# A change to a kernel

A Trainium2 kernel in raw Bass for eight cores. Each change is traced through the code before it is run; then its result is given, and at the end why.

## The inputs

From the reference program:

~~~python
kernel_name = 'mk_flamingo_gated_d2_seqx_r4_a01b9a'
~~~

The reference program's inputs, by name, type and shape, before any split over the cores:

~~~text
x: float32 [4, 512, 256]
ctx_1024: float32 [4, 512, 256]
mask_BxS2_bf1: bool [4, 512]
mask_Bx1xSxS2_if1: int32 [4, 1, 512, 512]
g_xattn: float32 [2]
g_ffn: float32 [2]
L0_xattn_Wq: float32 [256, 256]
L0_xattn_bq: float32 [256]
L0_xattn_Wk: float32 [256, 256]
L0_xattn_bk: float32 [256]
L0_xattn_Wv: float32 [256, 256]
L0_xattn_bv: float32 [256]
L0_xattn_Wp: float32 [256, 256]
L0_xattn_bp: float32 [256]
L0_ffn_w1: float32 [1024, 256]
L0_ffn_b1: float32 [1024]
L0_ffn_w2: float32 [256, 1024]
L0_ffn_b2: float32 [256]
L1_xattn_W_q: float32 [256, 256]
L1_xattn_b_q: float32 [256]
L1_xattn_W_k: float32 [256, 256]
L1_xattn_b_k: float32 [256]
L1_xattn_W_v: float32 [256, 256]
L1_xattn_b_v: float32 [256]
L1_xattn_W_o: float32 [256, 256]
L1_xattn_b_o: float32 [256]
L1_ffn_w_router: float32 [8, 256]
L1_ffn_w1_stack: float32 [8, 256, 256]
L1_ffn_w2_stack: float32 [8, 256, 256]
L1_ffn_ws1: float32 [512, 256]
L1_ffn_ws2: float32 [256, 512]
~~~

## The kernel

This version passes the check below. Parts that the changes do not touch are left out, as marked.

~~~python
from contextlib import ExitStack
import numpy as np
import concourse.bass as bass
import concourse.mybir as mybir
F32 = mybir.dt.float32
F32R = mybir.dt.float32r
BF16 = mybir.dt.bfloat16
I32 = mybir.dt.int32
U32 = mybir.dt.uint32
U8 = mybir.dt.uint8
ALU = mybir.AluOpType
ACT = mybir.ActivationFunctionType
AX = mybir.AxisListType
P = 128
CORES = 8
B, S, D = 4, 512, 256
SPLIT = CORES // B
Q = S // SPLIT
QT, KT, CT = Q // P, S // P, D // P
HEADS, HD = 16, 16
STACK = 4 * HD
GROUPS = HEADS // 2
BATCHES, IN_BATCH = 4, 4
SUM_ROWS = 3 * HD
VW = HD + 1
HID = 1024
HT = HID // P
EXPERTS, EF, SF = 8, 256, 512
SHARED = SF // EF
UNITS = SHARED + EXPERTS
UT = EF // P
EPS = 1e-5
BIG = float(2 ** 100)
LOWEST = -3e38
SCALE = HD ** -0.5
PROB_SLOTS = 4
WARM_START = 9
KHI, KLO, QHI, QLO = range(4)
EARLY_UNITS = 4
STAGES = 2
POOL_PAIR = 1
ON_DVE = (("KS", 0, 0, 0), ("KS", 1, 0, 0), ("QS", 0, 0, 1), ("QS", 1, 0, 1))
C_BQ0, C_BK0, C_BQ1, C_BK1 = 0, 2, 4, 6
C_B1, C_ONES, C_G, C_IOTA, C_EXP, C_BV = 8, 16, 17, 21, 29, 31
COLS = 35
R_BO, R_B2 = (0, 1), 2
ORDER = (
# ... lines 48 to 55 left out
    "MAX.0.3.2.0 PV.0.1.3 MAX.0.3.2.1 MAX.0.3.3.0 BV.0 UP.0 SC.0.2.0 MAX.0.3.3.1 SC.0.2.1 M.0.3 SC.0.2.2 ML.0.3 SC.0.2.3 E.0.1 "
    "PV.0.2.0 PV.0.2.1 LD.units1 PV.0.2.2 PV.0.2.3 LW.v SC.0.3.0 UP.1 LW.o OF.0.0 SC.0.3.1 SC.0.3.2 PV.0.3.0 E.0.2 SC.0.3.3 "
    "op.0.1 PV.0.3.1 UP.2 PV.0.3.2 "
    "PV.0.3.3 kp.1.0.0 LD.units2 E.0.3 kp.1.0.1 KH.1.0 OF.0.1 op.0.0 OP.0.0 OP.0.1 N.1 A1 T.1 KS.1.0.0 U0.0 LD.units3 U0.1 "
    "KS.1.0.1 A2 TB "
    "D0.0 kp.1.1.0 D0.1 UP.3 V.1.0 KP.1.1 N.2 v.1.0.0 UP.4 QP.1.0 v.1.0.1 kp.1.1.1 UP.5 T.2 KH.1.1 qp.1.0 qp.1.1 QH.1.0 "
    "QS.1.0.0 QS.1.0.1 QH.1.1 KS.1.1.0 "
    "MAX.1.0.0.0 UP.6 MAX.1.0.0.1 QS.1.1.0 QS.1.1.1 MAX.1.0.1.0 MAX.1.0.1.1 MAX.1.0.2.0 MAX.1.0.2.1 QP.1.1 MAX.1.0.3.0 MAX.1.0.3.1 "
    "KS.1.1.1 MAX.1.1.0.0 M.1.0 v.1.1.0 ML.1.0 v.1.1.1 MAX.1.1.0.1 BV.1 MAX.1.1.1.0 MAX.1.1.1.1 V.1.1 "
    "SC.1.0.0 MAX.1.1.2.0 SC.1.0.1 UP.7 MAX.1.1.2.1 MAX.1.1.3.0 SC.1.0.2 MAX.1.1.3.1 PV.1.0.0 PV.1.0.1 MAX.1.2.0.0 "
    "MAX.1.2.0.1 M.1.1 UP.8 ML.1.1 LD.units4 SC.1.0.3 MAX.1.2.1.0 MAX.1.2.1.1 PV.1.0.2 MAX.1.2.2.0 PV.1.0.3 MAX.1.2.2.1 MAX.1.2.3.0 "
    "SC.1.1.0 UP.9 MAX.1.2.3.1 MAX.1.3.0.0 SC.1.1.1 MAX.1.3.0.1 PV.1.1.0 M.1.2 MAX.1.3.1.0 ML.1.2 PV.1.1.1 MAX.1.3.1.1 MAX.1.3.2.0 "
    "E.1.0 SC.1.1.2 MAX.1.3.2.1 MAX.1.3.3.0 SC.1.1.3 MAX.1.3.3.1 PV.1.1.2 SC.1.2.0 PV.1.1.3 M.1.3 SC.1.2.1 ML.1.3 SC.1.2.2 PV.1.2.0 "
    "SC.1.2.3 PV.1.2.1 E.1.1 SC.1.3.0 PV.1.2.2 SC.1.3.1 PV.1.2.3 SC.1.3.2 OF.1.0 PV.1.3.0 SC.1.3.3 PV.1.3.1 PV.1.3.2 E.1.2 "
    "PV.1.3.3 E.1.3 op.1.0 OF.1.1 op.1.1 OP.1.0 OP.1.1 N.3 T.3 "
    "U1.0 U1.1 U1.2 RT D1.0 U1.3 D1.1 GATE U1.4 D1.2 U1.5 D1.3 U1.6 D1.4 U1.7 D1.5 U1.8 D1.6 U1.9 D1.7 D1.8 D1.9 "
)
def plan_all():
    return [tuple(int(v) if v.isdigit() else v for v in step.split(".")) for step in ORDER.split()]
def regions_of(plan):
    count, uses, turn = {}, {}, {"pair": 0, "single": 0}
    def use(key, region):
        uses[key] = (region, count.get(region, 0))
        count[region] = uses[key][1] + 1
    for e in plan:
        kind = e[0]
        if kind in ("KS", "SC", "U0", "U1") or kind == "kp" and e[3] == 0:
            use(("KP", *e[1:3]) if kind == "kp" else e, "AB"[turn["pair"] % 2])
            turn["pair"] += 1
        elif kind in ("M", "E", "OF", "A1", "A2", "RT", "T", "BV"):
            use(e, "H")
        elif kind == "qp" and e[2] == 1:
            use(("QP", *e[1:3]), "H")
        elif kind in ("MAX", "QS", "op", "D0", "qp") or kind == "D1" and e[1] < UNITS - 1 or kind == "v" and e[3] == 0:
            use((kind.upper(), *e[1:3]) if kind in ("qp", "op", "v") else e, "CD"[turn["single"] % 2])
            turn["single"] += 1
        elif kind == "PV" and e[3] == 0:
            use(("O", e[1], e[2]), "G")
    return uses
def bass_flamingo(nc, d, out):
    ctx = ExitStack()
    with ctx:
        def sb(name, shape, dt=F32, stack=ctx):
            return stack.enter_context(nc.sbuf_tensor(name, shape, dt))
        def sem(name):
            return ctx.enter_context(nc.semaphore(name))
        with ExitStack() as early:
# ... lines 103 to 107 left out
            rope_q = sb("rope_q", [P, 2, 2, Q], F32, early)
            mask8 = sb("mask8", [P, S + KT + QT], U8, early)
            m_key = sb("m_key", [P, S], BF16, early)
            a2_bc = sb("a2_bc", [P, D], F32, early)
# ... lines 112 to 114 left out
        with ExitStack() as early:
            sb("under_signs", [P, 2, CT, HID], F32, early)
            rope_k = sb("rope_k", [P, 2, 2, S], F32, early)
        we_late = sb("units_late", [P, UNITS - EARLY_UNITS, 2, 2, UT * D], F32R)
        we_early = sb("units_early", [P, EARLY_UNITS, 2, 2, UT * D], F32R)
        with ExitStack() as under:
            probs = sb("probs", [P, PROB_SLOTS, 2, 2, Q], F32, under)
        with ExitStack() as under:
            hid0_hi = sb("hid0_hi", [P, HT, Q], F32R, under)
            hid0_lo = sb("hid0_lo", [P, HT, Q], F32R, under)
        hid1 = sb("hid1", [P, 2, 2, UT, Q], F32R)
        raw1 = sb("raw1", [P, 2, UT, Q])
        sq1 = sb("sq1", [P, 2, UT, Q])
        stage = [sb(f"stage{j}", [P, 2048]) for j in range(STAGES)]
        k_op = sb("k_op", [P, GROUPS, S], F32R)
        q_op = sb("q_op", [P, GROUPS, Q], F32R)
        values = sb("values", [P, KT, HEADS, VW])
        w_att = sb("w_att", [P, 4, CT, D])
        ctx_t = sb("ctx_t", [P, CT, S])
        sel = sb("sel", [P, 4, IN_BATCH, P], F32R)
        consts = sb("consts", [P, 2 * P + COLS])
        ident, swap, cols = consts[:, 0:P], consts[:, P:2 * P], consts[:, 2 * P:]
        ident_b = sb("ident_b", [P, P], BF16)
        ones = sb("ones", [P, P])
        rows = sb("rows", [P, 3, D])
        key_bias = sb("key_bias", [P, KT])
        m_add_q = sb("m_add_q", [P, QT, S], BF16)
        m_add_k = sb("m_add_k", [P, KT, Q], BF16)
        x = sb("x_tok", [P, QT, D])
        xn = sb("xn", [P, QT, D])
# ... lines 145 to 171 left out
        hot = sb("hot", [P, 2, EXPERTS])
        gate = sb("gate", [P, QT, UNITS])
        def unit(e):
            return we_early[:, e] if e < EARLY_UNITS else we_late[:, e - EARLY_UNITS]
        ps = ctx.enter_context(nc.psum_tensor("ps", [P, 8, S], F32))
        VIEW = {"A": ps[:, 0:2, :], "B": ps[:, 2:4, :], "C": ps[:, 4, :], "D": ps[:, 5, :],
                "G": ps[:, 6, 0:Q], "H": ps[:, 7, :]}
        region_full = {r: sem(f"region_full_{r}") for r in VIEW}
        region_free = {r: sem(f"region_free_{r}") for r in VIEW}
        plan = plan_all()
        uses = regions_of(plan)
        def wait_full(eng, key):
            eng.wait_ge(region_full[uses[key][0]], uses[key][1] + 1)
        def wait_free(eng, key):
            eng.wait_ge(region_free[uses[key][0]], uses[key][1] + 1)
        def filled(ins, key):
            ins.then_inc(region_full[uses[key][0]], 1)
        def drained(ins, key):
            ins.then_inc(region_free[uses[key][0]], 1)
        def view(key):
            return VIEW[uses[key][0]]
        def unit_rows(e, t):
            return VIEW["HG"[t]][:, 0:D] if e == UNITS - 1 else view(("D1", e))[:, t * D:(t + 1) * D]
        x_in, ctx_in, mask_in = sem("x_in"), sem("ctx_in"), sem("mask_in")
        cols_in, rows_in, rt_in = sem("cols_in"), sem("rows_in"), sem("rt_in")
        tabk_in, tabq_in = sem("tabk_in"), sem("tabq_in")
        w_in = {w: sem(f"w{w}_in") for w in "kqvo"}
        W = {w: j for j, w in enumerate("kqvo")}
        stage_in = [sem(f"stage_in{j}") for j in range(STAGES)]
        stage_free = [sem(f"stage_free{j}") for j in range(STAGES)]
        mrow_in = [sem(f"mrow_in{j}") for j in range(2)]
        out_done = sem("out_done")
        warm_ok, sel_zero, g_zero = sem("warm_ok"), sem("sel_zero"), sem("g_zero")
        sel_ok, v_ones, ident_b_ok = sem("sel_ok"), sem("v_ones"), sem("ident_b_ok")
        tanh_ok, gates_ok, key_ok = sem("tanh_ok"), sem("gates_ok"), sem("key_ok")
        stats_ok = sem("stats_ok")
# ... lines 208 to 211 left out
        qp_ok, qsin_ok = sem("qp_ok"), sem("qsin_ok")
        mhi_ok = sem("mhi_ok")
        pv_done = sem("pv_done")
        signs_ok, sizes_ok, masks_ok = sem("signs_ok"), sem("sizes_ok"), sem("masks_ok")
        thi_ok, tlo_ok = sem("thi_ok"), sem("tlo_ok")
        gelu_ok, h0_hi_ok, h0_ok, h0_pool_ok = (sem(n) for n in ("gelu_ok", "h0_hi_ok", "h0_ok", "h0_pool_ok"))
        u0_half, table_ok = sem("u0_half"), sem("table_ok")
        kcos_ok, qcos_ok = sem("kcos_ok"), sem("qcos_ok")
        unit_ok, unit_hi_ok = sem("unit_ok"), sem("unit_hi_ok")
        last_ok, h1_last_ok = sem("last_ok"), sem("h1_last_ok")
        sq_ok, h1_hi_ok, h1_ok = sem("sq_ok"), sem("h1_hi_ok"), sem("h1_ok")
        diff_ok, exp_ok, gate_done = sem("diff_ok"), sem("exp_ok"), sem("gate_done")
        dve_chain, pool_chain = sem("dve_chain"), sem("pool_chain")
        LOADS = ["w1T", "w2T", "masks"] + [f"units{j}" for j in range(UNITS // 2)]
        def staged(name):
            n = LOADS.index(name)
            return stage[n % STAGES], stage_in[n % STAGES], n
        def stage_count(n):
            return sum(32 if LOADS[m] == "masks" else 16 for m in range(n % STAGES, n + 1, STAGES))
        def wait_staged(eng, name):
            _, s, n = staged(name)
            eng.wait_ge(s, stage_count(n))
        block = ctx.enter_context(nc.Block())
        @block.sync
        def _(sp):
            def load(dst, src, s):
                sp.dma_start(dst, src).then_inc(s, 16)
            def weight(l, w):
                load(w_att[:, W[w]], d[f"l{l}_w{w}"].rearrange("(k p) n -> p k n", p=P), w_in[w])
# ... lines 241 to 269 left out
            for e in plan:
# ... lines 271 to 280 left out
                elif e[0] == "LW":
                    w = e[1]
                    wait_full(sp, {"k": ("KP", 0, 1), "q": ("QP", 0, 1), "v": ("V", 0, 1), "o": ("OP", 0, 1)}[w])
                    weight(1, w)
                elif e[0] == "LD":
# ... lines 286 to 291 left out
        def _(pe):
            def before(key):
                region, n = uses[key]
                if n:
                    pe.wait_ge(region_free[region], n)
                return VIEW[region]
            def keys(l, ft, c):
                key = ("KP", l, ft)
                if c == 0:
                    before(key)
                    pe.wait_ge(ctx_in, 16)
                    pe.wait_ge(w_in["k"], 16 * (l + 1))
                mm = pe.matmul(view(key)[:, 0, :], w_att[:, W["k"], c, ft * P:(ft + 1) * P], ctx_t[:, c, :], start=(c == 0), stop=(c == CT - 1))
                if c == CT - 1:
                    if l:
                        filled(mm, key)
                    else:
                        mm.then_inc(kp_ok, 1)
            def queries(l, ft):
                key = ("QP", l, ft)
                wait_free(pe, ("T", 2 * l))
                before(key)
                pe.wait_ge(w_in["q"], 16 * (l + 1))
                for c in range(CT):
                    mm = pe.matmul(view(key)[:, 0:Q], w_att[:, W["q"], c, ft * P:(ft + 1) * P], xnT[:, c, :], start=(c == 0), stop=(c == CT - 1))
                if l:
                    filled(mm, key)
                else:
                    mm.then_inc(qp_ok, 1)
            def swapped_keys(l, ft):
                pe.wait_ge(cols_in, 16)
                pe.wait_ge(ksin_ok, ft + 1)
                filled(pe.matmul(view(("KP", l, ft))[:, 1, :], swap, rope_k[:, ft, 1, :], start=True, stop=True), ("KP", l, ft))
            def swapped_queries(l, ft):
                pe.wait_ge(cols_in, 16)
                pe.wait_ge(qcos_ok, ft + 1)
                pe.wait_ge(qsin_ok, ft + 1)
                filled(pe.matmul(view(("QP", l, ft))[:, Q:2 * Q], swap, rope_q[:, ft, 1, :], start=True, stop=True), ("QP", l, ft))
            def stack_keys(l, ft, half):
                key = ("KS", l, ft, half)
                o = before(key)
                pe.wait_ge(klo_ok, 2 * l + ft + 1)
                for j in range(2):
                    i = 2 * half + j
                    pe.matmul(o[:, j, :], sel[:, KHI, i, :], k_hi[:, :], start=True, stop=False)
                    mm = pe.matmul(o[:, j, :], sel[:, KLO, i, :], k_lo[:, :], start=False, stop=True)
                filled(mm, key)
            def stack_queries(l, ft, half):
                key = ("QS", l, ft, half)
                o = before(key).rearrange("p (h n) -> p h n", h=2)
                pe.wait_ge(qlo_ok, 2 * l + ft + 1)
                for j in range(2):
                    i = 2 * half + j
                    pe.matmul(o[:, j, :], sel[:, QHI, i, :], q_hi[:, :], start=True, stop=False)
                    mm = pe.matmul(o[:, j, :], sel[:, QLO, i, :], q_lo[:, :], start=False, stop=True)
                filled(mm, key)
            def value_rows(l, half, j):
                key = ("V", l, half)
                if j == 0:
                    before(key)
                    pe.wait_ge(w_in["v"], 16 * (l + 1))
                    pe.wait_ge(ctx_in, 16)
                t = KT // 2 * half + j
                for c in range(CT):
                    mm = pe.matmul(view(key)[:, j * D:(j + 1) * D], ctx_t[:, c, t * P:(t + 1) * P], w_att[:, W["v"], c, :], start=(c == 0), stop=(c == CT - 1))
                if j == KT // 2 - 1:
                    filled(mm, key)
            def head(b, i):
                g, a = divmod(i, 2)
                return slice(STACK * a, STACK * (a + 1)), a, 2 * b + g
            def max_scores(l, b, i, t):
                key = ("MAX", l, b, i, t)
                half, _, g = head(b, i)
                o = before(key)
                if i == 0 and t == 0:
                    wait_free(pe, ("KS", l, b // 2, b % 2))
                    wait_free(pe, ("QS", l, b // 2, b % 2))
                filled(pe.matmul(o, q_op[half, g, t * P:(t + 1) * P], k_op[half, g, :], start=True, stop=True), key)
            def max_rows(l, b):
                o = before(("M", l, b))
                for i in range(IN_BATCH):
                    for t in range(QT):
                        wait_free(pe, ("MAX", l, b, i, t))
                n = IN_BATCH * QT
                filled(pe.transpose(o[0:n, 0:P], max_q[:, l, n * b:n * (b + 1)], ident[:, :]), ("M", l, b))
            def scores(l, b, kt):
                key = ("SC", l, b, kt)
                o = before(key)
                n = BATCHES * l + b
                if l:
                    if b == 0 and kt == 0:
                        pe.wait_ge(masks_ok, 1)
                    for bank in range(2):
                        pe.matmul(o[:, bank, :].rearrange("p (h n) -> p h n", h=2), ident_b[:, :],
                                  m_add_k[:, kt, :].unsqueeze(1).to_broadcast([P, 2, Q]), start=True, stop=False)
                if kt == 0:
                    pe.wait_ge(mrow_in[n % 2], 32 * (n // 2 + 1))
                for i in range(IN_BATCH):
                    half, a, g = head(b, i)
                    mm = pe.matmul(o[:, a, (i // 2) * Q:(i // 2 + 1) * Q], k_op[half, g, kt * P:(kt + 1) * P],
                                   q_op[half, g, :], start=(l == 0), stop=(l == 0 or i >= 2))
                filled(mm, key)
            def weighted_values(l, b, kt):
                s = BATCHES * KT * l + KT * b + kt
                key = ("O", l, b)
                if kt == 0:
                    before(key)
                    pe.wait_ge(v_ones, 1)
                if b == 0 and kt in (0, KT // 2):
                    wait_free(pe, ("V", l, 2 * kt // KT))
                o = view(key)
                wait_free(pe, ("SC", l, b, kt))
                for i in range(IN_BATCH):
                    mm = pe.matmul(o[32 * i:32 * i + VW, :], values[:, kt, IN_BATCH * b + i, :], probs[:, s % PROB_SLOTS, i % 2, i // 2, :],
                                   start=(kt == 0), stop=(kt == KT - 1))
                mm.then_inc(pv_done, 1)
            def transposed(key, src):
                o = before(key)
                for j, a in enumerate(src):
                    mm = pe.transpose(o[:, j * P:(j + 1) * P], a, ident[:, :])
                filled(mm, key)
            def out_rows(l, t, c):
                key = ("OP", l, t)
                if c == 0:
                    before(key)
                    pe.wait_ge(pre_ok, 2 * l + 1)
                    pe.matmul(view(key)[:, 0:D], ident, x[:, t, :], start=True, stop=False)
                wait_free(pe, ("OF", l, c))
                pe.wait_ge(w_in["o"], 16 * (l + 1))
                mm = pe.matmul(view(key)[:, 0:D], o_feat[:, c, t * P:(t + 1) * P], w_att[:, W["o"], c, :], start=False, stop=(c == CT - 1))
                if c == CT - 1:
                    filled(mm, key)
            def up0(j):
                o = before(("U0", j)).rearrange("p b (h n) -> p (b h) n", h=2)
# ... lines 426 to 454 left out
            HI_LO = ((0, 0), (0, 1), (1, 0))
            def up1(e):
# ... lines 457 to 460 left out
                for j, (a, b) in enumerate(((0, 0), (1, 0), (0, 1))):
                    for f in range(UT):
                        for c in range(CT):
                            if e == 0 and f == 0 and c == 0 and b:
                                pe.wait_ge(tlo_ok, 1)
                            mm = pe.matmul(o[:, 0, f * Q:(f + 1) * Q], unit(e)[:, a, 0, c * EF + f * P:c * EF + (f + 1) * P],
                                           (xT_hi, xT_lo)[b][:, c, :], start=(f == 0 and c == 0 and j == 0), stop=(f == UT - 1 and c == CT - 1 and j == 2))
                filled(mm, ("U1", e))
            def down1(e):
                before(("D1", e))
                pe.wait_ge(h1_ok, e + 1)
                for t in range(QT):
                    for f in range(UT):
                        for j, (a, b) in enumerate(HI_LO):
                            mm = pe.matmul(unit_rows(e, t), hid1[:, b, e % 2, f, t * P:(t + 1) * P],
                                           unit(e)[:, a, 1, f * D:(f + 1) * D], start=(f == 0 and j == 0), stop=(f == UT - 1 and j == 2))
                filled(mm, ("D1", e))
            def last_down1():
                e = UNITS - 1
                wait_free(pe, ("RT",))
                pe.wait_ge(h1_hi_ok, UNITS)
                for b in range(2):
                    if b:
                        pe.wait_ge(h1_last_ok, 1)
                    for t in range(QT):
                        for a in range(2 - b):
                            for f in range(UT):
                                mm = pe.matmul(unit_rows(e, t), hid1[:, b, e % 2, f, t * P:(t + 1) * P],
                                               unit(e)[:, a, 1, f * D:(f + 1) * D], start=(b == a == f == 0), stop=(b == 1 and f == UT - 1))
                        if b:
                            mm.then_inc(last_ok, 1)
            def route():
                o = before(("RT",))
                wait_free(pe, ("T", 3))
                pe.wait_ge(rt_in, 16)
                for t in range(QT):
                    for c in range(CT):
                        mm = pe.matmul(o[:, t * EXPERTS:(t + 1) * EXPERTS], xnT[:, c, t * P:(t + 1) * P], w_rt[:, c, :],
                                       start=(c == 0), stop=(c == CT - 1))
                filled(mm, ("RT",))
            def warm(n):
                for _ in range(n):
                    pe.matmul(ps[:, 6, :], junk[:, 0, 0:P], junk[:, 0, :], start=True, stop=True)
            pe.wait_ge(warm_ok, 1)
            pe.wait_ge(g_zero, 1)
            warm(WARM_START)
            for e in plan:
                kind, a = e[0], e[1:]
                if kind == "WM":
                    warm(2)
                elif kind == "kp":
                    keys(*a)
                elif kind == "qp":
                    queries(*a)
                elif kind == "KR":
                    swapped_keys(*a)
                elif kind == "QR":
                    swapped_queries(*a)
                elif kind == "KS":
                    if e == ("KS", 0, 0, 0):
                        pe.wait_ge(sel_ok, 1)
                    stack_keys(*a)
                elif kind == "QS":
                    stack_queries(*a)
                elif kind == "v":
# ... lines 526 to 584 left out
        def _(act):
            act.wait_ge(cols_in, 16)
            act.activation(tanhg[:, :], cols[:, C_G:C_G + 4], ACT.Tanh).then_inc(tanh_ok, 1)
            for e in plan:
# ... lines 589 to 593 left out
                elif kind == "KH":
                    l, ft = a
                    n = 2 * l + ft
                    if l == 0:
                        wait_free(act, ("KP", l, ft))
                    else:
                        wait_full(act, ("KP", l, ft))
                    if n:
                        wait_full(act, ("KS", (n - 1) // 2, (n - 1) % 2, 1))
                    if l == 0:
                        act.copy(k_hi[:, :], rope_k[:, ft, 0, :]).then_inc(khi_ok, 1)
                    else:
                        act.activation(k_hi[:, :], view(("KP", l, ft))[:, 0, :], ACT.Identity, bias=cols[:, C_BK1 + ft:C_BK1 + ft + 1]).then_inc(khi_ok, 1)
                elif kind == "QH":
                    l, ft = a
                    n = 2 * l + ft
                    if l == 0:
                        wait_free(act, ("QP", l, ft))
                    else:
                        wait_full(act, ("QP", l, ft))
                    if n:
                        wait_full(act, ("QS", (n - 1) // 2, (n - 1) % 2, 1))
                    if l == 0:
                        act.copy(q_hi[:, :], rope_q[:, ft, 0, :]).then_inc(qhi_ok, 1)
                    else:
                        act.activation(q_hi[:, :], view(("QP", l, ft))[:, 0:Q], ACT.Identity, bias=cols[:, C_BQ1 + ft:C_BQ1 + ft + 1]).then_inc(qhi_ok, 1)
                elif kind == "KS":
                    l, ft, half = a
                    if e in ON_DVE:
                        continue
                    wait_full(act, e)
                    g = IN_BATCH * ft + 2 * half
                    drained(act.activation(k_op[:, g:g + 2, :], view(e), ACT.Identity, bias=cols[:, C_ONES:C_ONES + 1]), e)
                elif kind == "QS":
                    l, ft, half = a
                    if e in ON_DVE:
                        continue
                    wait_full(act, e)
                    g = IN_BATCH * ft + 2 * half
                    drained(act.copy(q_op[:, g:g + 2, :], view(e).rearrange("p (h n) -> p h n", h=2)), e)
                elif kind == "V":
                    l, half = a
                    wait_full(act, e)
                    if l:
                        act.wait_ge(pv_done, BATCHES * KT)
                    t = slice(KT // 2 * half, KT // 2 * (half + 1))
                    drained(act.copy(values[:, t, :, 0:HD], view(e).rearrange("p (t h c) -> p t h c", t=KT // 2, h=HEADS)), e)
                elif kind == "T":
                    n = a[0]
                    wait_full(act, e)
                    o = view(e).rearrange("p (c n) -> p c n", c=CT)
                    if n % 2 == 0:
                        drained(act.copy(xnT[:, :, :], o), e)
                    else:
                        act.copy(xT_hi[:, :, :], o).then_inc(thi_ok, 1)
                elif kind == "M":
                    l, b = a
                    n = BATCHES * l + b
                    wait_full(act, e)
                    if n >= 2:
                        act.wait_ge(mrow_in[n % 2], 32 * (n // 2))
                    act.activation(m_rows[:, n % 2, 0, :], view(e)[0:IN_BATCH * QT, 0:P], ACT.Identity, scale=-1.0).then_inc(mhi_ok, 1)
                elif kind == "SC":
                    l, b, kt = a
                    s = BATCHES * KT * l + KT * b + kt
                    wait_full(act, e)
                    if s >= PROB_SLOTS:
                        act.wait_ge(pv_done, s - PROB_SLOTS + 1)
                    if l == 0 and s == 0:
                        act.wait_ge(key_ok, 1)
                    if l and b == 0 and kt == 0:
                        wait_full(act, ("D0", 1))
                    o = probs[:, s % PROB_SLOTS, :, :, :].rearrange("p b h n -> p b (h n)")
                    bias = {"bias": key_bias[:, kt:kt + 1]} if l == 0 else {}
                    drained(act.activation(o, view(e), ACT.Exp, scale=SCALE, **bias), e)
                elif kind == "PV" and a[2] == KT - 1:
                    l, b = a[0], a[1]
                    key = ("O", l, b)
                    n = BATCHES * l + b
                    act.wait_ge(pv_done, KT * (n + 1))
                    if n >= 2:
                        wait_full(act, ("E", (n - 2) // BATCHES, (n - 2) % BATCHES))
                    drained(act.copy(o_heads[:, b % 2, :], view(key)), key)
                elif kind == "OF":
                    l, ft = a
                    wait_full(act, e)
                    if l and ft == 0:
                        wait_full(act, ("OP", 0, 1))
                    drained(act.copy(o_feat[:, ft, :], view(e)[:, 0:Q]), e)
                elif kind == "OP":
                    l, t = a
                    wait_full(act, e)
                    act.wait_ge(stats_ok, QT * (2 * l + 1) + t + 1)
                    act.copy(x[:, t, :], view(e)[:, 0:D]).then_inc(x_back, 1)
                elif kind == "BV":
                    l = a[0]
                    act.wait_ge(v_ones, 1)
                    if l:
                        wait_full(act, ("BV", 0))
                    for c in range(CT):
                        ins = act.activation(bv_wide[:, c, :], ones[:, :], ACT.Identity, scale=cols[:, C_BV + 2 * l + c:C_BV + 2 * l + c + 1])
# ... lines 695 to 701 left out
                elif kind == "U0":
# ... lines 703 to 705 left out
                    if j == 0:
                        wait_free(act, ("A1",))
                    for i in range(4):
                        ht = 4 * j + i
# ... lines 710 to 720 left out
                elif kind == "U1":
# ... lines 722 to 725 left out
                    elif n == 0:
                        act.wait_ge(pv_done, 2 * BATCHES * KT)
                    drained(act.activation(raw1[:, n % 2, :, :], view(e)[:, 0, :].rearrange("p (f n) -> p f n", f=UT), ACT.Relu), e)
                    act.wait_ge(sq_ok, n + 1)
                    if n >= 2:
                        wait_full(act, ("D1", n - 2))
                    act.copy(hid1[:, 0, n % 2, :, :], sq1[:, n % 2, :, :]).then_inc(h1_hi_ok, 1)
        @block.vector
        def _(dve):
            links = [0]
            def link(ins):
                links[0] += 1
                ins.then_inc(dve_chain, 1)
                dve.wait_ge(dve_chain, links[0])
            def tile_stats(t, rows):
                dve.bn_stats(stats[:, t, :], rows).then_inc(stats_ok, 1)
            def norm(n):
# ... lines 743 to 751 left out
                if n % 2:
                    dve.wait_ge(x_back, QT * (n // 2 + 1))
                    for t in range(QT):
                        dve.sem_inc(region_free[uses[("OP", n // 2, t)][0]], 1)
                dve.tensor_scalar(xn[:, 1, :], x[:, 1, :], mv[:, 1, 0:1], None, ALU.subtract).then_inc(xc_ok, 1)
                dve.wait_ge(rstd_ok, n + 1)
                dve.tensor_scalar(xn[:, 0, :], x[:, 0, :], mv[:, 0, 0:1], rstd[:, 0:1], ALU.subtract, ALU.mult).then_inc(xn_ok[0], 1)
            dve.memset(VIEW["G"], 0.0).then_inc(g_zero, 1)
            dve.memset(ones[:, :], 1.0)
            dve.memset(values[:, :, :, HD:VW], 1.0).then_inc(v_ones, 1)
            def selections():
                dve.wait_ge(cols_in, 16)
                dve.wait_ge(sel_zero, 1)
                s = sel[:, :, :, :].rearrange("p s i (a k d) -> p s i a k d", a=2, k=4)
                src = ident[:, :].rearrange("p (i a d) -> p i a d", a=2, i=IN_BATCH)
                for which, blocks in ((KHI, (0, 1)), (KLO, (2,)), (QHI, (0, 2)), (QLO, (1,))):
                    for k in blocks:
                        ins = dve.tensor_copy(s[:, which, :, :, k, :], src)
                ins.then_inc(sel_ok, 1)
                dve.tensor_copy(ident_b[:, :], ident[:, :]).then_inc(ident_b_ok, 1)
            maxima = []
            for e in plan:
# ... lines 774 to 792 left out
                elif kind == "KH":
                    l, ft = a
                    if l == 0 and ft == 0:
                        dve.wait_ge(khi_ok, 1)
                        wait_free(dve, ("KP", 0, 0))
                        dve.tensor_tensor(k_lo[:, :], rope_k[:, ft, 0, :], k_hi[:, :].bitcast(F32), ALU.subtract).then_inc(klo_ok, 1)
                    if l:
# ... lines 800 to 812 left out
                elif kind == "QR":
# ... lines 814 to 816 left out
                    dve.wait_ge(qcos_ok, ft + 1)
                    drained(dve.tensor_tensor(rope_q[:, ft, 0, :], rope_q[:, ft, 0, :], view(key)[:, Q:2 * Q], ALU.add), key)
                elif kind == "QH":
                    l, ft = a
                    dve.wait_ge(qhi_ok, 2 * l + ft + 1)
                    if l == 0:
                        wait_free(dve, ("QP", 0, ft))
                        dve.tensor_tensor(q_lo[:, :], rope_q[:, ft, 0, :], q_hi[:, :].bitcast(F32), ALU.subtract).then_inc(qlo_ok, 1)
                    else:
                        key = ("QP", l, ft)
                        drained(dve.scalar_tensor_tensor(q_lo[:, :], view(key)[:, 0:Q], cols[:, C_BQ1 + ft:C_BQ1 + ft + 1], q_hi[:, :].bitcast(F32), ALU.add, ALU.subtract), key)
                        wait_free(dve, key)
                        dve.sem_inc(qlo_ok, 1)
                elif kind == "KS" and e in ON_DVE:
                    l, ft, half = a
                    wait_full(dve, e)
                    g = IN_BATCH * ft + 2 * half
                    drained(dve.tensor_scalar(k_op[:, g:g + 2, :], view(e), cols[:, C_ONES:C_ONES + 1], None, ALU.add), e)
                elif kind == "QS" and e in ON_DVE:
                    l, ft, half = a
                    wait_full(dve, e)
                    g = IN_BATCH * ft + 2 * half
                    drained(dve.tensor_copy(q_op[:, g:g + 2, :], view(e).rearrange("p (h n) -> p h n", h=2)), e)
                elif kind == "MAX":
                    l, b, i, t = a
                    wait_full(dve, e)
                    mask = m_add_q[:, t, :] if l else m_key[:, :]
                    if b == 0 and i == 0 and t == 0:
                        dve.wait_ge(masks_ok if l else key_ok, 1)
                    col = IN_BATCH * QT * b + IN_BATCH * (i % 2) + QT * (i // 2) + t
                    if len(maxima) >= 2:
                        wait_free(dve, maxima[-2])
                    drained(dve.tensor_tensor_reduce(junk[:, len(maxima) % 2, :], view(e), mask, 1.0, LOWEST, ALU.add, ALU.max, max_q[:, l, col:col + 1]), e)
                    maxima.append(e)
                elif kind == "ML":
# ... lines 852 to 908 left out
                elif kind == "D0":
                    t = a[0]
                    wait_full(dve, e)
                    if t == 0:
                        wait_free(dve, ("A2",))
                    drained(dve.tensor_tensor(upd[:, :], view(e)[:, 0:D], a2_bc[:, :], ALU.mult), e)
                    wait_free(dve, e)
# ... lines 916 to 931 left out
                elif kind == "GATE":
# ... lines 933 to 937 left out
                    for t in range(QT):
                        dve.tensor_scalar(hot[:, 0, :], cols[:, C_IOTA:C_IOTA + EXPERTS], top_f[:, t, 0:1], g_w[:, t, 2:3], ALU.is_equal, ALU.mult)
                        link(dve.tensor_scalar(hot[:, 1, :], cols[:, C_IOTA:C_IOTA + EXPERTS], top_f[:, t, 1:2], g_w[:, t, 3:4], ALU.is_equal, ALU.mult))
                        link(dve.tensor_tensor(gate[:, t, SHARED:UNITS], hot[:, 0, :], hot[:, 1, :], ALU.add))
                elif kind == "U1":
                    n = a[0]
                    wait_free(dve, e)
                    if n >= 2:
                        dve.wait_ge(h1_ok, n - 1)
                    if n == UNITS - 1:
                        dve.wait_ge(sq_ok, n)
                    dve.tensor_tensor(sq1[:, n % 2, :, :], raw1[:, n % 2, :, :], raw1[:, n % 2, :, :], ALU.mult).then_inc(sq_ok, 1)
                elif kind == "D1":
                    n = a[0]
                    if n < UNITS - 1:
                        wait_full(dve, e)
                    for t in range(QT):
                        if n == UNITS - 1:
                            dve.wait_ge(last_ok, t + 1)
                        ins = dve.scalar_tensor_tensor(x[:, t, :], unit_rows(n, t), gate[:, t, n:n + 1], x[:, t, :], ALU.mult, ALU.add)
                        if n == UNITS - 1:
                            ins.then_inc(x_ok, 1)
                    if n < UNITS - 1:
                        drained(ins, e)
                        wait_free(dve, e)
                    if n == UNITS - 3:
                        dve.wait_ge(h1_hi_ok, UNITS)
                        u = UNITS - 1
                        dve.tensor_tensor(hid1[:, 1, u % 2, :, :], sq1[:, u % 2, :, :], hid1[:, 0, u % 2, :, :].bitcast(F32), ALU.subtract).then_inc(h1_last_ok, 1)
        @block.gpsimd
        def _(pool):
            links = [0]
            def link(ins):
                links[0] += 1
                ins.then_inc(pool_chain, 1)
                pool.wait_ge(pool_chain, links[0])
# ... lines 974 to 977 left out
            def gates():
                pool.wait_ge(mask_in, 16)
                pool.wait_ge(tanh_ok, 1)
                pool.tensor_scalar(tok_gate[:, :], mask8[:, S + KT:], tanhg[:, 0:1], 1.0, ALU.mult, ALU.mult)
                for t in range(QT):
                    ins = pool.tensor_scalar(gate[:, t, 0:SHARED], mask8[:, 0:SHARED], 0.0, tanhg[:, 3:4], ALU.mult, ALU.add)
                ins.then_inc(gates_ok, 1)
                pool.tensor_scalar(key_bias[:, :], mask8[:, S:S + KT], -1.0, BIG, ALU.add, ALU.mult)
                link(pool.tensor_scalar(m_key[:, :], mask8[:, 0:S], -1.0, BIG, ALU.add, ALU.mult))
                pool.sem_inc(key_ok, 1)
            def unit_parts(e):
                j = e // 2
                if e == EARLY_UNITS:
                    wait_full(pool, ("D0", 1))
                    pool.wait_ge(h0_ok, HT // 2 - 1)
                    pool.wait_ge(klo_ok, 2)
# ... lines 994 to 1002 left out
            def add_bias(n):
                pool.wait_ge(rows_in, 16)
                pool.wait_ge(gates_ok, 1)
                row = (R_BO[0], R_B2, R_BO[1])[n]
                for t in range(QT):
                    g = (tok_gate[:, t:t + 1], tanhg[:, 2:3], tanhg[:, 1:2])[n]
                    ins = pool.tensor_scalar(pre[:, t, :], rows[:, row, :], g, 1.0, ALU.mult, ALU.mult)
                link(ins)
                for t in range(QT):
                    pool.wait_ge(xn_ok[t], n + 1)
                pool.tensor_tensor(x[:, :, :], x[:, :, :], pre[:, :, :], ALU.add).then_inc(pre_ok, 1)
                pool.wait_ge(pre_ok, n + 1)
            for e in plan:
                kind, a = e[0], e[1:]
                if kind == "N":
                    n = a[0]
                    pool.wait_ge(var_ok, n + 1)
                    pool.wait_ge(cols_in, 16)
                    pool.tensor_tensor(rstd[:, :], var_e[:, :], half, ALU.pow).then_inc(rstd_ok, 1)
                    if n == 0:
                        gates()
# ... lines 1024 to 1028 left out
                elif e == ("KH", 0, 1):
                    wait_free(pool, ("KP", 0, 1))
                    pool.wait_ge(khi_ok, 2)
                    pool.tensor_tensor(k_lo[:, :], rope_k[:, 1, 0, :], k_hi[:, :].bitcast(F32), ALU.subtract).then_inc(klo_ok, 1)
# ... lines 1033 to 1064 left out
def rope_tables(first, n):
    inv = (1.0 / np.float32(10000.0) ** (np.arange(0, HD, 2, dtype=np.float32) / np.float32(HD))).astype(np.float32)
    angle = np.outer(np.arange(first, first + n, dtype=np.float32), inv).astype(np.float32)
    angle = np.concatenate([angle, angle], axis=1)
    sign = np.where(np.arange(HD) < HD // 2, 1.0, -1.0)
    sin = np.sin(angle) * sign
    return np.stack([np.tile(t.T, (P // HD, 1)) for t in (np.cos(angle), sin)], axis=1).astype(np.float32)
def expert_units(ws1, ws2, w1, w2):
    up = np.concatenate([ws1.reshape(SHARED, EF, D), w1]).transpose(0, 2, 1)
    down = np.concatenate([ws2.reshape(D, SHARED, EF).transpose(1, 2, 0), w2.transpose(0, 2, 1)])
    tiles = np.stack([up.reshape(UNITS, CT, P, EF), down.reshape(UNITS, UT, P, D)], axis=1)
    return tiles.transpose(0, 1, 3, 2, 4).reshape(UNITS, 2, P, UT * D)
def core_arrays(x, ctx_1024, mask_BxS2_bf1, mask_Bx1xSxS2_if1, g_xattn, g_ffn,
# ... lines 1078 to 1081 left out
    A = np.asarray
# ... lines 1083 to 1086 left out
    def columns(v):
        return v.reshape(-1, P).T
    def repeated(v):
        return np.broadcast_to(v, (P, v.shape[0]))
# ... lines 1091 to 1118 left out
def kernel(x, ctx_1024, mask_BxS2_bf1, mask_Bx1xSxS2_if1, g_xattn, g_ffn,
# ... lines 1120 to 1131 left out
    d = {name: nc.dram_tensor(f"in_{name}", a.shape, mybir.dt.from_np(a.dtype), kind="ExternalInput").ap()
         for name, a in maps[0].items()}
    out = nc.dram_tensor("out", [Q, D], F32, kind="ExternalOutput").ap()
# ... lines 1135 to 1138 left out
~~~

## The check

Each version is built for the chip and then run in the instruction-level simulator with its race detector on. The run must end, and the outputs must be finite and agree with the reference within bounds. A version can fail by a data race, a semaphore race, a deadlock, NaN or inf, wrong values, a read of memory that it has not written, or a refusal by the build. The simulator fills memory that was never written with NaN and refuses most reads of bytes that still belong to an earlier tile. The race detector takes semaphore waits and drains, with what follows from them, as order. Queue order serves between TensorE's matmuls and transposes, except in the row-tile case below; on another engine it does not order a compute instruction's write after an earlier compute instruction's read, whatever the distance. It also counts as data races, when nothing orders them, two engines on one PSUM bank and 32-partition quadrant, reads included; two matmuls from different row tiles of one tiling mode into one bank and quadrant; and two Pool instructions in which different Q7 cores both read or both write the same 16 partitions, the cores being counted from each operand's start partition. A wait on an engine's compute instruction covers its earlier compute instructions. Most reads of SBUF or PSUM bytes last written under another tensor's name are refused, padding included.

## Change 1, to the kernel above

~~~diff
--- before.py
+++ after.py
@@ -21,6 +21,7 @@
 STACK = 4 * HD
 GROUPS = HEADS // 2
 BATCHES, IN_BATCH = 4, 4
+KEY_GROUPS = GROUPS + IN_BATCH
 SUM_ROWS = 3 * HD
 VW = HD + 1
 HID = 1024
@@ -72,6 +73,16 @@
 )
 def plan_all():
     return [tuple(int(v) if v.isdigit() else v for v in step.split(".")) for step in ORDER.split()]
+def repeats_of(plan):
+    count, more = {}, 0
+    for e in plan:
+        if e[0] == "WM":
+            more += 1
+        elif e[0] == "MAX":
+            count[e], more = 1 + more, 0
+    return count
+def key_group(l, g):
+    return g if l == 0 else (GROUPS + g) % KEY_GROUPS
 def regions_of(plan):
     count, uses, turn = {}, {}, {"pair": 0, "single": 0}
     def use(key, region):
@@ -82,13 +93,13 @@
         if kind in ("KS", "SC", "U0", "U1") or kind == "kp" and e[3] == 0:
             use(("KP", *e[1:3]) if kind == "kp" else e, "AB"[turn["pair"] % 2])
             turn["pair"] += 1
-        elif kind in ("M", "E", "OF", "A1", "A2", "RT", "T", "BV"):
-            use(e, "H")
-        elif kind == "qp" and e[2] == 1:
-            use(("QP", *e[1:3]), "H")
-        elif kind in ("MAX", "QS", "op", "D0", "qp") or kind == "D1" and e[1] < UNITS - 1 or kind == "v" and e[3] == 0:
-            use((kind.upper(), *e[1:3]) if kind in ("qp", "op", "v") else e, "CD"[turn["single"] % 2])
-            turn["single"] += 1
+        elif kind in ("MAX", "QS", "M", "E", "OF", "A1", "A2", "RT", "T", "BV", "op", "D0", "qp", "D1") or kind == "v" and e[3] == 0:
+            keys = [(kind.upper(), *e[1:3]) if kind in ("qp", "op", "v") else e]
+            if e == ("D1", UNITS - 1):
+                keys = [(*e, t) for t in range(QT)]
+            for key in keys:
+                use(key, "CDH"[turn["single"] % 3])
+                turn["single"] += 1
         elif kind == "PV" and e[3] == 0:
             use(("O", e[1], e[2]), "G")
     return uses
@@ -126,9 +137,9 @@
         raw1 = sb("raw1", [P, 2, UT, Q])
         sq1 = sb("sq1", [P, 2, UT, Q])
         stage = [sb(f"stage{j}", [P, 2048]) for j in range(STAGES)]
-        k_op = sb("k_op", [P, GROUPS, S], F32R)
+        k_op = sb("k_op", [P, KEY_GROUPS, S], F32R)
         q_op = sb("q_op", [P, GROUPS, Q], F32R)
-        values = sb("values", [P, KT, HEADS, VW])
+        values = sb("values", [P, 2, KT, HEADS, VW])
         w_att = sb("w_att", [P, 4, CT, D])
         ctx_t = sb("ctx_t", [P, CT, S])
         sel = sb("sel", [P, 4, IN_BATCH, P], F32R)
@@ -179,7 +190,7 @@
         region_full = {r: sem(f"region_full_{r}") for r in VIEW}
         region_free = {r: sem(f"region_free_{r}") for r in VIEW}
         plan = plan_all()
-        uses = regions_of(plan)
+        uses, repeats = regions_of(plan), repeats_of(plan)
         def wait_full(eng, key):
             eng.wait_ge(region_full[uses[key][0]], uses[key][1] + 1)
         def wait_free(eng, key):
@@ -191,7 +202,7 @@
         def view(key):
             return VIEW[uses[key][0]]
         def unit_rows(e, t):
-            return VIEW["HG"[t]][:, 0:D] if e == UNITS - 1 else view(("D1", e))[:, t * D:(t + 1) * D]
+            return view(("D1", e, t))[:, 0:D] if e == UNITS - 1 else view(("D1", e))[:, t * D:(t + 1) * D]
         x_in, ctx_in, mask_in = sem("x_in"), sem("ctx_in"), sem("mask_in")
         cols_in, rows_in, rt_in = sem("cols_in"), sem("rows_in"), sem("rt_in")
         tabk_in, tabq_in = sem("tabk_in"), sem("tabq_in")
@@ -218,7 +229,7 @@
         u0_half, table_ok = sem("u0_half"), sem("table_ok")
         kcos_ok, qcos_ok = sem("kcos_ok"), sem("qcos_ok")
         unit_ok, unit_hi_ok = sem("unit_ok"), sem("unit_hi_ok")
-        last_ok, h1_last_ok = sem("last_ok"), sem("h1_last_ok")
+        h1_last_ok = sem("h1_last_ok")
         sq_ok, h1_hi_ok, h1_ok = sem("sq_ok"), sem("h1_hi_ok"), sem("h1_ok")
         diff_ok, exp_ok, gate_done = sem("diff_ok"), sem("exp_ok"), sem("gate_done")
         dve_chain, pool_chain = sem("dve_chain"), sem("pool_chain")
@@ -366,7 +377,9 @@
                 if i == 0 and t == 0:
                     wait_free(pe, ("KS", l, b // 2, b % 2))
                     wait_free(pe, ("QS", l, b // 2, b % 2))
-                filled(pe.matmul(o, q_op[half, g, t * P:(t + 1) * P], k_op[half, g, :], start=True, stop=True), key)
+                for _ in range(repeats[key]):
+                    mm = pe.matmul(o, q_op[half, g, t * P:(t + 1) * P], k_op[half, key_group(l, g), :], start=True, stop=True)
+                filled(mm, key)
             def max_rows(l, b):
                 o = before(("M", l, b))
                 for i in range(IN_BATCH):
@@ -388,7 +401,7 @@
                     pe.wait_ge(mrow_in[n % 2], 32 * (n // 2 + 1))
                 for i in range(IN_BATCH):
                     half, a, g = head(b, i)
-                    mm = pe.matmul(o[:, a, (i // 2) * Q:(i // 2 + 1) * Q], k_op[half, g, kt * P:(kt + 1) * P],
+                    mm = pe.matmul(o[:, a, (i // 2) * Q:(i // 2 + 1) * Q], k_op[half, key_group(l, g), kt * P:(kt + 1) * P],
                                    q_op[half, g, :], start=(l == 0), stop=(l == 0 or i >= 2))
                 filled(mm, key)
             def weighted_values(l, b, kt):
@@ -402,7 +415,7 @@
                 o = view(key)
                 wait_free(pe, ("SC", l, b, kt))
                 for i in range(IN_BATCH):
-                    mm = pe.matmul(o[32 * i:32 * i + VW, :], values[:, kt, IN_BATCH * b + i, :], probs[:, s % PROB_SLOTS, i % 2, i // 2, :],
+                    mm = pe.matmul(o[32 * i:32 * i + VW, :], values[:, l, kt, IN_BATCH * b + i, :], probs[:, s % PROB_SLOTS, i % 2, i // 2, :],
                                    start=(kt == 0), stop=(kt == KT - 1))
                 mm.then_inc(pv_done, 1)
             def transposed(key, src):
@@ -477,7 +490,8 @@
                 filled(mm, ("D1", e))
             def last_down1():
                 e = UNITS - 1
-                wait_free(pe, ("RT",))
+                for t in range(QT):
+                    before(("D1", e, t))
                 pe.wait_ge(h1_hi_ok, UNITS)
                 for b in range(2):
                     if b:
@@ -488,7 +502,7 @@
                                 mm = pe.matmul(unit_rows(e, t), hid1[:, b, e % 2, f, t * P:(t + 1) * P],
                                                unit(e)[:, a, 1, f * D:(f + 1) * D], start=(b == a == f == 0), stop=(b == 1 and f == UT - 1))
                         if b:
-                            mm.then_inc(last_ok, 1)
+                            filled(mm, ("D1", e, t))
             def route():
                 o = before(("RT",))
                 wait_free(pe, ("T", 3))
@@ -506,9 +520,7 @@
             warm(WARM_START)
             for e in plan:
                 kind, a = e[0], e[1:]
-                if kind == "WM":
-                    warm(2)
-                elif kind == "kp":
+                if kind == "kp":
                     keys(*a)
                 elif kind == "qp":
                     queries(*a)
@@ -622,7 +634,9 @@
                     if e in ON_DVE:
                         continue
                     wait_full(act, e)
-                    g = IN_BATCH * ft + 2 * half
+                    if l and ft:
+                        wait_full(act, ("SC", 0, half, KT - 1))
+                    g = key_group(l, IN_BATCH * ft + 2 * half)
                     drained(act.activation(k_op[:, g:g + 2, :], view(e), ACT.Identity, bias=cols[:, C_ONES:C_ONES + 1]), e)
                 elif kind == "QS":
                     l, ft, half = a
@@ -634,10 +648,8 @@
                 elif kind == "V":
                     l, half = a
                     wait_full(act, e)
-                    if l:
-                        act.wait_ge(pv_done, BATCHES * KT)
                     t = slice(KT // 2 * half, KT // 2 * (half + 1))
-                    drained(act.copy(values[:, t, :, 0:HD], view(e).rearrange("p (t h c) -> p t h c", t=KT // 2, h=HEADS)), e)
+                    drained(act.copy(values[:, l, t, :, 0:HD], view(e).rearrange("p (t h c) -> p t h c", t=KT // 2, h=HEADS)), e)
                 elif kind == "T":
                     n = a[0]
                     wait_full(act, e)
@@ -758,7 +770,7 @@
                 dve.tensor_scalar(xn[:, 0, :], x[:, 0, :], mv[:, 0, 0:1], rstd[:, 0:1], ALU.subtract, ALU.mult).then_inc(xn_ok[0], 1)
             dve.memset(VIEW["G"], 0.0).then_inc(g_zero, 1)
             dve.memset(ones[:, :], 1.0)
-            dve.memset(values[:, :, :, HD:VW], 1.0).then_inc(v_ones, 1)
+            dve.memset(values[:, :, :, :, HD:VW], 1.0).then_inc(v_ones, 1)
             def selections():
                 dve.wait_ge(cols_in, 16)
                 dve.wait_ge(sel_zero, 1)
@@ -830,7 +842,9 @@
                 elif kind == "KS" and e in ON_DVE:
                     l, ft, half = a
                     wait_full(dve, e)
-                    g = IN_BATCH * ft + 2 * half
+                    if l and ft:
+                        wait_full(dve, ("SC", 0, half, KT - 1))
+                    g = key_group(l, IN_BATCH * ft + 2 * half)
                     drained(dve.tensor_scalar(k_op[:, g:g + 2, :], view(e), cols[:, C_ONES:C_ONES + 1], None, ALU.add), e)
                 elif kind == "QS" and e in ON_DVE:
                     l, ft, half = a
@@ -953,7 +967,7 @@
                         wait_full(dve, e)
                     for t in range(QT):
                         if n == UNITS - 1:
-                            dve.wait_ge(last_ok, t + 1)
+                            wait_full(dve, ("D1", n, t))
                         ins = dve.scalar_tensor_tensor(x[:, t, :], unit_rows(n, t), gate[:, t, n:n + 1], x[:, t, :], ALU.mult, ALU.add)
                         if n == UNITS - 1:
                             ins.then_inc(x_ok, 1)
~~~

### Trace

1. The hunks, in the diff's order.
 - `KEY_GROUPS` = 8 + 4 = 12.
 - `repeats_of` counts `WM` steps ahead of each `MAX`. `key_group` maps layer 1 groups to (8 + g) % 12.
 - `regions_of`: the kinds fixed to bank 7 ("H") and the kinds that alternated over "CD" now share one rotation "CDH". The last `D1` takes two keys, one per t.
 - `k_op` goes from 8 to 12 groups. `values` gains a layer dimension.
 - `unit_rows` uses the new `D1` keys, and `last_ok` is removed.
 - `max_scores` repeats its matmul. `scores` and `weighted_values` take the new indices.
 - `last_down1` calls `before` for each t and ends with `filled`.
 - The PE loop loses its `WM` branch.
 - ACT and DVE `KS` gain a wait on `("SC", 0, half, KT - 1)` for layer 1, ft 1. ACT `V` loses its `pv_done` wait.
 - The `values` memset covers both layers, and the last `D1` on DVE waits on `wait_full`.
 - `ORDER` is not altered.

2. Key groups. For layer 1, g = 0, 2 map to slices 8:10 and 10:12, which layer 0 never writes. g = 4, 6 map to 12 % 12 = 0 and 14 % 12 = 2, so slices 0:2 and 2:4. No slice straddles the wrap. Slices 0:2 and 2:4 were read by layer 0 `MAX` and `SC` through `head(b, i)`, g = 2b + i//2: b = 0 reads groups 0, 1 and b = 1 reads groups 2, 3. The new wait takes the full count of `SC.0.half.3`, half 0 for b = 0 and half 1 for b = 1. That increment sits on the last matmul of that step, and a wait on an engine's compute instruction covers its earlier compute instructions. The earlier `MAX` reads of the same b precede the `M` and its `mrow_in` wait in `scores`. The reuse closes.

3. Values. Layer 1 writes `values[:, 1, ...]`, which layer 0 never reads. The removed wait `act.wait_ge(pv_done, BATCHES * KT)` guarded only the overwriting of one shared buffer. Column 16 of both layers is set by the widened memset before `v_ones`, and PE waits for `v_ones` before reading. This closes.

4. Repeats. Each repeated `MAX` matmul has `start=True, stop=True` on the same bank, row tile and operands, so each overwrites the last. Only the last carries `filled`. PE writes land in issue order, as the Trainium skill states for matmuls. A leftover `WM` in `ORDER` falls through the branches whose printed names differ from it. This closes on the printed branches.

5. Last `D1`. Keys `("D1", 9, 0)` and `("D1", 9, 1)` take two successive banks of the rotation. PE calls `before` on both, fills each after its last b = 1 matmul, and DVE waits on each key. No later use needs a drain. The dropped `wait_free(pe, ("RT",))` is subsumed where a bank is reused, since `before` asks for all earlier drains in that bank.

6. Rotation. The old arrangement kept long-held banks away from short-held ones: `E` and `OF` were in H, and the two `op` keys of a layer alternated between C and D. Who holds a bank longest? The `OP` keys do. ACT copies the rows with `act.copy(x[:, t, :], view(e)[:, 0:D]).then_inc(x_back, 1)` and does not drain. The drain is in `norm`:
 `dve.wait_ge(x_back, QT * (n // 2 + 1))` and then, for each t, `dve.sem_inc(region_free[uses[("OP", n // 2, t)][0]], 1)`.
 For n = 1 the wait asks for `x_back` ≥ 2, so both `OP.0.0` and `OP.0.1` must have been copied before either bank is freed. The two keys must therefore be in different banks.

7. The layer 0 order, as printed: `op.0.1 PV.0.3.1 UP.2 PV.0.3.2 PV.0.3.3 kp.1.0.0 LD.units2 E.0.3 kp.1.0.1 KH.1.0 OF.0.1 op.0.0 OP.0.0 OP.0.1 N.1`. Let `op.0.1` draw turn r.
 - The `PV` steps here have kt ≥ 1 and draw nothing.
 - `UP`, `LD` and `KH` draw nothing.
 - `kp.1.0.0` draws a pair turn (A or B); `kp.1.0.1` draws nothing.
 - `E.0.3` draws r + 1.
 - `OF.0.1` draws r + 2.
 - `op.0.0` draws r + 3, and (r + 3) % 3 = r % 3.
 So `("OP", 0, 1)` and `("OP", 0, 0)` are in the same bank, whatever the unseen lines 48 to 55 give for r. If `op.0.1` is use k of that bank, `op.0.0` is use k + 1.

8. Does PE wait on it? `out_rows` with c = 0 runs `before(key)`, which does `pe.wait_ge(region_free[region], n)` with n = k + 1. Reaching k + 1 needs the drain of use k, which is `("OP", 0, 1)`. Could another key's drain count instead? A later use of the bank is filled only after this wait on the in-order PE queue, and earlier uses contribute k at most. Only the `sem_inc` in `norm(1)` supplies the missing one.

9. Follow the cycle. PE stops at `op.0.0`. ACT reaches `OP.0.0` and runs `wait_full(act, e)`, which needs the c = 1 matmul of `("OP", 0, 0)`, behind PE's stop. So `x_back` stays at 0. DVE's `norm(1)` waits for `x_back` ≥ 2 and never reaches its `sem_inc`. PE waits for DVE, DVE for ACT, and ACT for PE. The lines of `norm` left out (743 to 751) precede the printed wait; the dispatch of `op` and `OP` in the PE loop is also left out, but the key name and `before` under c = 0 are printed, and c = 0 must come first in an accumulation opened with `start=True`.

10. Does layer 1 show the same? `op.1.0 OF.1.1 op.1.1` draws r, r + 1, r + 2, which are distinct. Only layer 0 is caught. Before the change the two layer 0 keys drew successive turns of "CD", since `E` and `OF` drew none, so they differed.

11. Space. `k_op` grows by 4 · 512 · 4 = 8192 bytes per partition and `values` by 4352. The printed persistent buffers, with the overlay of `probs` and `hid0` over `hid1`, `raw1` and `sq1`, come to 189852 bytes up to `xn`, against about 212992 usable. Buffers declared in lines 145 to 171 and the builder's setup in `kernel` are left out, so the total cannot be formed. A refusal for space stays possible and is not shown.

12. Ranking. The cycle of step 9 follows from printed lines alone and holds on every schedule, because it depends only on plan order and counts. The other places closed. Space is the one competitor that would come earlier, and it is unproven. The forecast is a stop at `op.0.0` in layer 0, with PE, ACT and DVE waiting on each other.

Verdict before the run: it deadlocks (chance of passing: 4 in 100).

### Result

The version deadlocked.

~~~text
DeadlockException: Deadlock detected!
simulate(): machine quiescent with 10 timeline(s) still parked — deadlock:
  Core 0: PE waits for ACT, ACT waits for PE.
  Core 0: PE is stuck at I-563 (EventSemaphore, just before kernel.py:431): region_free_H (Sem111) is 16 and must be >= 17. ACT I-1569 (TensorCopy, kernel.py:652) would add 1, but comes 20 instructions after I-1542, where ACT is stuck; 24 more instructions would add to it.
  Core 0: ACT is stuck at I-1542 (EventSemaphore, just before kernel.py:699): region_full_H (Sem105) is 16 and must be >= 18. PE I-570 (Matmult, kernel.py:434) would add 1, but comes 5 instructions after I-563, where PE is stuck; 25 more instructions would add to it.
  Core 0: PL is stuck at I-2344 (EventSemaphore, just before kernel.py:1035): var_ok (Sem141) is 1 and must be >= 2. DVE I-1962 (TensorScalarPtr, kernel.py:763) would add 1, but comes 4 instructions after I-1955, where DVE is stuck; 2 more instructions would add to it.
  Core 0: DVE is stuck at I-1955 (BNStats, kernel.py:753): region_full_H (Sem105) is 16 and must be >= 18. PE I-570 (Matmult, kernel.py:434) would add 1, but comes 5 instructions after I-563, where PE is stuck; 25 more instr
~~~

## Trying a fix

Steps 7 to 9 of the trace found this. PE waits for `region_free_H` 17 (it is 16) at `op.0.0`, while `OP.0.1` holds use 16. ACT and DVE wait for `region_full_H` 18, the fill of `OP.0.0`. With `norm(1)` freeing both banks together as it does, a repair must give the two keys different banks without holding `OF.0.1`'s.

~~~diff
--- before.py
+++ after.py
@@ -57,6 +57,6 @@
     "MAX.0.3.2.0 PV.0.1.3 MAX.0.3.2.1 MAX.0.3.3.0 BV.0 UP.0 SC.0.2.0 MAX.0.3.3.1 SC.0.2.1 M.0.3 SC.0.2.2 ML.0.3 SC.0.2.3 E.0.1 "
     "PV.0.2.0 PV.0.2.1 LD.units1 PV.0.2.2 PV.0.2.3 LW.v SC.0.3.0 UP.1 LW.o OF.0.0 SC.0.3.1 SC.0.3.2 PV.0.3.0 E.0.2 SC.0.3.3 "
-    "op.0.1 PV.0.3.1 UP.2 PV.0.3.2 "
-    "PV.0.3.3 kp.1.0.0 LD.units2 E.0.3 kp.1.0.1 KH.1.0 OF.0.1 op.0.0 OP.0.0 OP.0.1 N.1 A1 T.1 KS.1.0.0 U0.0 LD.units3 U0.1 "
+    "PV.0.3.1 UP.2 PV.0.3.2 "
+    "PV.0.3.3 kp.1.0.0 LD.units2 E.0.3 kp.1.0.1 KH.1.0 op.0.1 OF.0.1 op.0.0 OP.0.0 OP.0.1 N.1 A1 T.1 KS.1.0.0 U0.0 LD.units3 U0.1 "
     "KS.1.0.1 A2 TB "
     "D0.0 kp.1.1.0 D0.1 UP.3 V.1.0 KP.1.1 N.2 v.1.0.0 UP.4 QP.1.0 v.1.0.1 kp.1.1.1 UP.5 T.2 KH.1.1 qp.1.0 qp.1.1 QH.1.0 "
~~~

`E.0.3`, `op.0.1`, `OF.0.1`, `op.0.0` now draw H, C, D, H, so the two `OP` keys differ and `OF.0.1` has its own bank, as in layer 1. `A1` next takes C, freed by `norm(1)`. Later turns are unchanged. The run was built, so space held. The remaining risk is a second fault in layer 1 or the expert part, likely only where drains are left out. Chance of passing: 84 in 100.

The patched version passed the check.

The pass confirms that with `op.0.1` moved the order no longer closes on itself, and the check finds no second fault; the patched version was not run on a chip. In the failing version 18 was the count that `wait_full` asked for `OP.0.0`, not the count that its own fill would give: that fill comes first and would bring 17, and the fill of `OP.0.1` would bring 18. The message names ACT's I-1569, the copy of a `V` step, as an instruction that would add to `region_free_H`; that drain belongs to a later use of the bank, and the one that PE lacks first is the `sem_inc` in `norm(1)`. The patch cures the fault and keeps the rotation. It gives up the early c = 0 matmul of `("OP", 0, 1)`, which now follows the `PV.0.3` steps and `kp.1.0.1`. `regions_of` still takes no account of open keys, so another edit of `ORDER` could bring the clash back.

## Why change 1 failed

A reused bank needs every earlier drain, by `before(key)`, and both `OP` keys of a layer are open at once. Before the change they were safe because `op` alternated C and D while `E` and `OF` sat in H.

A chip would hang too (not run): the waits are unsatisfiable on any schedule, a cause of hangs that the Trainium skill names on its hang-debugging page.

The trace in hindsight. The forecast of the trace was right. Steps 7 and 8 decided it: turns r and r + 3 give one bank, and the second use waits for the drain of the first.

Step 9 is false on DVE: "DVE's `norm(1)` waits for `x_back` ≥ 2". DVE stood earlier, at I-1955 (`bn_stats`), so "DVE for ACT" is false as well: it waited for PE's I-570. Its statement about `norm` rested in part on left-out lines, as did the `op`/`OP` dispatch, which the message bears out; step 4 also leaned on unseen PE branches. Step 12's claim that the cycle "follows from printed lines alone" is therefore false too. Step 6's opening, that the old arrangement kept long-held banks away from short-held ones, is too broad: C and D also served `MAX`, `QS`, `D0` and `v`; of the kinds that change 1 put into one rotation, only `E`, `OF` and the others fixed to H were kept off the `op` banks.

Step 11's open doubt is settled: the program was built and simulated, so space did not refuse it. Step 10's reading of layer 1 is borne out by the patched version, which gives layer 0 the same sequence `op`, `OF`, `op` and passes.

To carry over. When PSUM banks are reassigned from fixed homes to a shared rotation, walk the plan for each pair of keys where the drain of the first needs PE work that comes after the opening of the second, and check that the turns drawn between them do not bring the second back to the first one's bank.
